# A change to a kernel

A Trainium2 kernel in raw Bass. Each change is traced through the code before it is run; then its result is given, and at the end why.

## The inputs

From the reference program:

~~~python
kernel_name = 'mk_perceiver_d1_seqx_r8_d3f6a2'
~~~

The reference program's inputs, by name, type and shape:

~~~text
x: float32 [1, 128, 512]
ctx_4096: float32 [1, 2048, 512]
mask_BxSxS2_ff0: float32 [1, 128, 2048]
L0_xattn_wq: float32 [512, 4096]
L0_xattn_wk: float32 [512, 1024]
L0_xattn_wv: float32 [512, 1024]
L0_xattn_wo: float32 [4096, 512]
L0_attn_in_proj_w: float32 [18560, 512]
L0_attn_conv_w: float32 [10240, 1, 4]
L0_attn_conv_b: float32 [10240]
L0_attn_dt_bias: float32 [128]
L0_attn_A_log: float32 [128]
L0_attn_D: float32 [128]
L0_attn_norm_weight: float32 [8192]
L0_attn_out_proj_w: float32 [512, 8192]
L0_ffn_weight_quantized: int32 [131072]
L0_ffn_weight_scales: float32 [512, 32]
L0_ffn_weight_zero_points: int32 [512, 32]
L0_ffn_bias: float32 [512]
~~~

## The kernel

This version passes the check below. Parts that the changes do not touch are left out, as marked.

~~~python
from contextlib import ExitStack
import numpy as np
import concourse.bass as bass
from concourse import mybir
F32 = mybir.dt.float32
F32R = mybir.dt.float32r
I32 = mybir.dt.int32
ALU = mybir.AluOpType
ACT = mybir.ActivationFunctionType
X_AXIS = mybir.AxisListType.X
P = 128
DM = 512
KC = DM // P
# ... lines 14 to 19 left out
INTER = 8192
CH = INTER // 512
# ... lines 22 to 30 left out
PAIRS = (slice(0, KC // 2), slice(KC // 2, KC))
HALVES = (slice(0, DM // 2), slice(DM // 2, DM))
# ... lines 33 to 36 left out
def at_least(eng, sem, count):
    if not isinstance(count, int) or count > 0:
        eng.wait_ge(sem, count)
def keep_wait_apart(eng):
    eng.nop(nofuse=True)
def build(nc, x, mask, ctx_t, rope_k_cos, rope_k_sin, rope_q_cos, rope_q_sin, wk, wv, wq, wo, w_dt, w_bc,
          w_hs, w_gate, w_out, conv_w, conv_b, dt_bias, a_log, d_skip, norm_w, q_packed, q_scale, q_zero,
          q_bias, out):
    with ExitStack() as whole:
        def sb(name, shape, dt=F32, scope=whole):
            return scope.enter_context(nc.sbuf_tensor(name, shape, dt))
# ... lines 48 to 52 left out
        xn = sb("xn", [P, DM])
        bias_bc = sb("bias_bc", [P, DM])
        xnT = sb("xnT", [P, KC, P])
        ident = sb("ident", [P, P])
# ... lines 57 to 85 left out
        diagonal.close()
        to_turn = ExitStack()
        rope_a_r = sb("rope_a_r", [P, 2, 512], F32R, to_turn)
        rope_b_r = sb("rope_b_r", [P, 2, 512], F32R, to_turn)
        to_turn.close()
# ... lines 91 to 97 left out
        arriving = ExitStack()
# ... lines 99 to 101 left out
        arriving.close()
# ... lines 103 to 113 left out
        stage = ExitStack()
        ctx_raw = sb("ctx_raw", [P, KB, KC, 512], F32, stage)
        stage.close()
        output = ExitStack()
# ... lines 118 to 120 left out
        output.close()
        turned = ExitStack()
        probs_r = sb("probs_r", [P, HG, SK], F32R, turned)
        diag_lo = probs_r[:, :, 0:P]
        turned.close()
        probs = sb("probs", [P, HG, SK], F32, attn)
        attn.close()
        mam = ExitStack()
        arriving = ExitStack()
        w_gate_sb = sb("w_gate_sb", [P, 2, KC, 512], F32, arriving)
        arriving.close()
        w_gate_lo = sb("w_gate_lo", [P, 2, KC, 512], F32R, mam)
# ... lines 133 to 137 left out
        nw = sb("nw", [P, INTER // P], F32, mam)
# ... lines 139 to 143 left out
        packed = sb("packed", [P, KC, DM // 2], I32, mam)
        second_bc = ExitStack()
        w_bc_sb = sb("w_bc_sb", [P, 2, KC, 512], F32, second_bc)
        second_bc.close()
        w_out_lo = sb("w_out_lo", [P, 2, KC, 512], F32R, mam)
        early = ExitStack()
        digits = sb("digits", [P, KC, DM // 2, 2], I32, early)
# ... lines 151 to 156 stand in the diff
        w_gate_hi = sb("w_gate_hi", [P, KC, 512], F32R, mam)
        pre = ExitStack()
        bc_acc = sb("bc_acc", [P, 4 * BCC, P], F32, pre)
        bc_act = sb("bc_act", [P, 4 * BCC, P], F32, pre)
        pre.close()
        w_out_hi = sb("w_out_hi", [P, 2, KC, 512], F32R, mam)
        xnT_hi = sb("xnT_hi", [P, KC, P], F32R, mam)
        xnT_lo = sb("xnT_lo", [P, KC, P], F32R, mam)
# ... lines 165 to 171 left out
        to_turn = ExitStack()
        y_r = sb("y_r", [P, 2, 512], F32R, to_turn)
        to_turn.close()
        y = sb("y", [P, 2, 512], F32, mam)
        conv = sb("conv", [P, 2, 4, P], F32, mam)
        to_turn = ExitStack()
        hsT_r = sb("hsT_r", [P, 2, 4, P], F32R, to_turn)
        to_turn.close()
        hsT = sb("hsT", [P, 2, 4, P], F32, mam)
        y_gT_hi = sb("y_gT_hi", [P, 4, P], F32R, mam)
        y_gT_lo = sb("y_gT_lo", [P, 4, P], F32R, mam)
# ... lines 183 to 186 left out
        mam.close()
        bank = [whole.enter_context(nc.psum_tensor(f"bank{i}", [P, 512], F32)) for i in range(8)]
        ring_a = bank[0:4]
        ring_b = bank[4:6]
        pv_bank, oq_bank = bank[6], bank[7]
        first_v_bank = [bank[6], oq_bank, ring_a[0], bank[6]]
        first_v = [ctx_raw[:, b, 0, :] for b in range(KB - 1)]
        inv_sum, inv_lo = oq_bank[:, 0:HG], oq_bank[:, HG:2 * HG]
        dt_bank = bank[1]
        bc_bank = [bank[0], bank[2], bank[3], bank[4]]
        last_step_bank = bank[1][:, MH:MH + P]
        same_step_bank = bank[7]
        decay_rows = nc.dram_tensor("decay_rows", (CH, HC * P), F32).ap()
        gm_bank = [bank[1], bank[5]]
        def ygT_bank(t, last_chunk):
            return bank[3] if last_chunk and t >= 2 else bank[4]
        def hs_bank(n, i):
            return bank[6] if isinstance(n, int) and n == 0 and i == 1 else bank[0]
        names = """consts_ready ones_r_ready ident_r_ready x_in mask_in tables_in bias_in wk_in wv_in
            wq_in wo_in out_stored xres_half_added norm_stats norm_agg norm_eps norm_rstd xn_ready xnT_mm xnT_ready
# ... lines 207 to 211 left out
            bcast_mm bcast_ready attn_out_ready oproj_ready res_added small_in dequant_in dt_in gate_in0 gate_in1
            hs_in0 hs_in1 bc_in0 bc_in1 wout_in0 wout_in1 dt_mm dt_step dt_act neg_a a_dt_ready bc_mm bc_tap bc_tap_added bc_conv
            bc_act_ready aT_mm step_decay_ready decay_rows_stored decay_in0 decay_in1 same_step_ready scan_ready g_mm gm_ready
# ... lines 215 to 221 stand in the diff
        ctx_in = [whole.enter_context(nc.semaphore(f"ctx_in{b}")) for b in range(KB)]
        rope_k_in = [whole.enter_context(nc.semaphore(f"rope_k_in{b}")) for b in range(KB)]
        gate_in, hs_in, bc_in, wout_in, decay_in = ([s[f"{n}{i}"] for i in range(2)]
                                                    for n in ("gate_in", "hs_in", "bc_in", "wout_in", "decay_in"))
        block = whole.enter_context(nc.Block())
        @block.sync
        def _(sp):
# ... lines 229 to 236 left out
            for i, two in enumerate(PAIRS):
                sp.dma_start(ctx_raw[:, 0, two, :], ctx_t[:, two, 0:512]).then_inc(first_ctx_in[i], 16)
# ... lines 239 to 273 left out
            for i in range(2):
                sp.dma_start(w_gate_sb[:, i, :, :], w_bc[i]).then_inc(gate_in[i], 16)
            sp.dma_start(w_dt_sb[:, :, :], w_dt).then_inc(s["dt_in"], 16)
            for dst, src in ((dtb_bc, dt_bias), (alog_bc, a_log), (d_bc, d_skip)):
                sp.dma_start(dst[:, :], src.partition_broadcast(P)).then_inc(s["small_in"], 16)
            sp.dma_start(cw[:, :, :], conv_w).then_inc(s["small_in"], 16)
            sp.dma_start(cb[:, :], conv_b).then_inc(s["small_in"], 16)
            sp.dma_start(nw[:, :], norm_w).then_inc(s["small_in"], 16)
# ... lines 282 to 292 left out
            for i in range(2):
                sp.wait_ge(s["bc_mm"], i + 1)
                sp.dma_start(w_gate_sb[:, i, :, :], w_gate[i]).then_inc(gate_in[i], 16)
# ... lines 296 to 301 left out
            def refill(n, i, hs):
# ... lines 303 to 307 left out
                sp.dma_start(w_gate_sb[:, i, :, :], w_gate[c + 2]).then_inc(gate_in[i], 16)
                sp.wait_ge(s["wout_lo_ready"], c + 1)
# ... lines 310 to 314 left out
            with sp.Fori(0, CH // 2 - 2) as n:
                refill(n, 0, True)
                refill(n, 1, True)
            refill(CH // 2 - 2, 0, True)
            refill(CH // 2 - 2, 1, False)
            for i, cols in enumerate(HALVES):
                sp.wait_ge(s["ffn_added"], i + 1)
                sp.dma_start(out[:, cols], xres[:, cols]).then_inc(s["out_stored"], 16)
            sp.wait_ge(s["out_stored"], 32)
        @block.tensor
        def _(pe):
            def pairs(dst, left_hi, left_lo, right_hi, right_lo, first, last):
                pe.matmul(dst, left_hi, right_hi, start=first, stop=False)
                pe.matmul(dst, left_hi, right_lo, start=False, stop=False)
                return pe.matmul(dst, left_lo, right_hi, start=False, stop=last)
            def turn_identity(count, spare):
                for _ in range(count):
                    pe.transpose(spare[:, 0:P], ident[:, :], ident[:, :])
            def transpose_norm(n):
                if n < 3:
                    turn_identity((32, 26)[n - 1], bank[4])
# ... lines 336 to 342 stand in the diff
                if b == 0:
                    pe.wait_ge(s["wk_lo_ready"], g + 1)
                if not first_head(g):
                    pe.wait_ge(s["scores_masked"], HG * KB * g - KB + b + 1)
                for c in range(KC):
                    if first_head(g):
                        pe.wait_ge(s["ctx_lo_ready"], 2 * b + c // 2 + 1 if b < 3 else 7)
                    last = pairs(ring_a[b][:, :], wk_hi[:, c, :], wk_lo[:, c, :],
# ... lines 351 to 353 left out
            def project_q(g):
                if first_head(g):
                    pe.wait_ge(s["qx_lo_ready"], 1)
                for c in range(KC):
                    if first_head(g) and c == 0:
                        pe.wait_ge(s["first_wq_lo"], 1)
                    elif c == (2 if first_head(g) else 0):
                        pe.wait_ge(s["wq_lo_ready"], g + 1)
                    last = pairs(oq_bank[:, :], qx_hi[:, c, :], qx_lo[:, c, :], wqo_hi[:, c, :], wqo_lo[:, c, :],
# ... lines 363 to 380 left out
            def project_v_block(g, b):
# ... lines 382 to 385 left out
                elif b == 2:
                    pe.wait_ge(s["krope_mul"], 1)
                elif b == 3:
                    pe.wait_ge(s["v_copied"], 1)
                dst = first_v_bank[b] if first_head(g) else ring_a[b]
                for c in range(KC):
                    last = pairs(dst[:, :], wv_hi[:, c, :], wv_lo[:, c, :],
# ... lines 393 to 395 left out
            def transpose_v_block(g, b):
# ... lines 397 to 404 left out
                for t in range(4):
                    dst = ring_b[b % 2][:, t * P:(t + 1) * P]
                    if first_head(g):
                        last = pe.transpose(dst, first_v[b][:, t * P:(t + 1) * P], ident[:, :])
# ... lines 409 to 425 left out
            def transpose_probs(g, t, last_head):
# ... lines 427 to 431 left out
                if last_head and t % 4 == 0:
                    pe.wait_ge(s["last_exp"], t // 4 + 1)
# ... lines 434 to 471 left out
            turn_identity(14, bank[4])
# ... lines 473 to 495 left out
            turn_identity(28, bank[4])
            attend(G - 1, True)
            turn_identity(13, bank[4])
            pe.wait_ge(s["wo_lo_ready"], G)
            for dst, cols in zip((oq_bank, bank[0]), HALVES):
                for h in range(HG):
                    pe.wait_ge(s["attn_lo_ready"], G + h // 2)
                    last = pairs(dst[:, 0:DM // 2], attn_hi[:, h, :], attn_lo[:, h, :], wqo_hi[:, h, cols],
                                 wqo_lo[:, h, cols], h == 0, h == HG - 1)
                last.then_inc(s["o_half_mm"], 1)
            transpose_norm(2)
            turn_identity(6, bank[4])
            pe.wait_ge(s["xnT_ready"], 1)
            pe.wait_ge(s["dt_in"], 16)
            for c in range(KC):
                last = pe.matmul(dt_bank[:, 0:MH], xnT[:, c, :], w_dt_sb[:, c, :], start=c == 0, stop=c == KC - 1)
            last.then_inc(s["dt_mm"], 1)
            def project_transposed(dst, w, done):
                for t in range(4):
                    for c in range(KC):
                        last = pe.matmul(dst[:, t * P:(t + 1) * P], w[:, c, t * P:(t + 1) * P], xnT[:, c, :],
                                         start=c == 0, stop=c == KC - 1)
                last.then_inc(done, 1)
            for i in range(BCC):
                ring, sem = (w_gate_sb, gate_in) if i < 2 else (w_bc_sb, bc_in)
                pe.wait_ge(sem[i % 2], 16)
                project_transposed(bc_bank[i], ring[:, i % 2, :, :], s["bc_mm"])
                if i == 1:
                    pe.wait_ge(s["a_dt_ready"], 1)
                    pe.transpose(last_step_bank, a_dt[:, :], ident[:, :]).then_inc(s["aT_mm"], 1)
            def hs_step(n, i):
                pe.wait_ge(hs_in[i], 16 * n + 16)
                if isinstance(n, int) and n == 1 and i == 0:
                    pe.wait_ge(s["hs_conv"], 12)
                elif not (isinstance(n, int) and n == 0):
                    pe.wait_ge(s["hs_conv"], 12 * (2 * n + i))
# ... lines 532 to 556 stand in the diff
                at_least(pe, s["x_ready"], c)
                for t in range(4):
                    last = pe.transpose(bank[3][:, t * P:(t + 1) * P].bitcast(F32R), hsT_r[:, i, t, :], ident_r[:, :])
                last.then_inc(s["hsT_mm"], 1)
            def chunk_step(n, i, first, last_chunk):
                c = 2 * n + i
                if not last_chunk and not (isinstance(n, int) and n == 0):
                    hs_step(n + i, 1 - i)
                if not first:
                    transpose_hs(n, i)
                if first:
# ... lines 568 to 582 stand in the diff
                if first:
                    transpose_hs(n, i)
                    hs_step(1, 0)
                elif isinstance(n, int) and n == 0:
                    turn_identity(13, bank[6])
                pe.wait_ge(s["x_ready"], c + 1)
                pe.wait_ge(s["m_ready"], 2 * c + 2)
                at_least(pe, s["ygT_lo_ready"], 4 * c)
                for h in range(HC):
# ... lines 592 to 601 stand in the diff
                                        y_r[:, i, t * P:(t + 1) * P], ident_r[:, :])
                last.then_inc(s["ygT_mm"], 1)
            pe.wait_ge(s["bc_tap"], 4)
            pe.wait_ge(s["bc_conv"], 4)
# ... lines 606 to 613 left out
            chunk_step(0, 0, True, False)
            chunk_step(0, 1, False, False)
            with pe.Fori(1, CH // 2 - 1) as n:
                chunk_step(n, 0, False, False)
# ... lines 618 to 636 stand in the diff
        @block.scalar
        def _(act):
            def wq_high(g):
                act.wait_ge(s["wq_in"], 16 * (g + 1))
                act.activation(wqo_hi[:, :, :], wqo_raw[:, :, :], ACT.Copy).then_inc(s["wq_hi_ready"], 1)
            def wo_high(g):
                act.wait_ge(s["wo_in"], 16 * (g + 1))
                act.activation(wqo_hi[:, :, :], wqo_raw[:, :, :], ACT.Copy).then_inc(s["wo_hi_ready"], 1)
            def attn_high(g):
                act.wait_ge(s["attn_out_ready"], g + 1)
                act.activation(attn_hi[:, :, :].rearrange("p h t -> p (h t)"), probs[:, 1, 0:512], ACT.Copy)\
                    .then_inc(s["attn_hi_ready"], 1)
            def q_high(g):
                act.wait_ge(s["qT_mm"], g + 1)
                act.activation(qT_hi[:, :, :].rearrange("p h t -> p (h t)"), ring_b[0][:, :], ACT.Copy)\
                    .then_inc(s["qT_hi_ready"], 1)
            def k_high(g, b):
                act.wait_ge(s["krope_add"], KB * g + b + 1)
                act.activation(k_hi[:, b * 512:(b + 1) * 512], rope_a[:, (b + 1) % 2, :], ACT.Copy)\
# ... lines 656 to 663 left out
            def v_copy(g, b):
# ... lines 665 to 668 left out
                act.activation(rope_b[:, b % 2, :], ring_a[b][:, :], ACT.Copy).then_inc(s["v_copied"], 1)
            def v_high(g, b):
                act.wait_ge(s["vT_mm"], KB * g + b + 1)
                act.activation(v_hi[:, 4 * b:4 * b + 4, :].rearrange("p t d -> p (t d)"), ring_b[b % 2][:, :],
                               ACT.Copy).then_inc(s["v_hi_ready"], 1)
            def v_rest(g):
                for b in range(KB - 1):
                    v_high(g, b)
                    if b == 0 and not (isinstance(g, int) and g == 0):
# ... lines 678 to 680 left out
            def last_exp_block(b):
                h, blk = HG - 1, slice(b * 512, (b + 1) * 512)
                act.activation(probs[:, h, blk], probs[:, h, blk], ACT.Exp, bias=neg_max[:, h:h + 1],
                               accum_out=block_max[:, h, b:b + 1]).then_inc(s["last_exp"], 1)
# ... lines 685 to 692 left out
            def pt_high(g, last_head):
                for t in range(KT):
# ... lines 695 to 699 left out
                    act.activation(pt_hi[t % 3], ring_b[(t + 1) % 2][:, :], ACT.Copy).then_inc(s["pt_hi_ready"], 1)
                    if t == sum_steps(last_head)[3]:
                        act.wait_ge(s["bcast_mm"], g + 1)
                        act.activation(probs[:, 2, 0:512], oq_bank[:, :], ACT.Copy).then_inc(s["bcast_ready"], 1)
# ... lines 704 to 710 left out
            act.wait_ge(s["xnT_mm"], 1)
# ... lines 712 to 716 left out
            for two, done in zip(PAIRS, (s["first_wq_hi"], s["wq_hi_ready"])):
                act.activation(wqo_hi[:, two, :], wqo_raw[:, two, :], ACT.Copy).then_inc(done, 1)
# ... lines 719 to 721 left out
            def first_v_copy(b):
                act.wait_ge(s["vproj_ready"], b + 1)
                act.wait_ge(s["ctx_lo_ready"], 2 * b + 2)
                act.activation(first_v[b], first_v_bank[b][:, :], ACT.Copy).then_inc(s["v_copied"], 1)
# ... lines 726 to 742 left out
            act.activation(rope_b[:, 1, :], first_v_bank[KB - 1][:, :], ACT.Copy).then_inc(s["v_copied"], 1)
# ... lines 744 to 756 left out
            for i in range(2):
                act.wait_ge(s["attn_out_ready"], G + i)
                act.activation(attn_hi[:, 2 * i:2 * i + 2, :].rearrange("p h t -> p (h t)"),
                               probs[:, 1, 256 * i:256 * (i + 1)], ACT.Copy).then_inc(s["attn_hi_ready"], 1)
            act.wait_ge(s["xnT_mm"], 2)
            act.activation(xnT[:, :, :].rearrange("p c t -> p (c t)"), oq_bank[:, :], ACT.Copy)\
                .then_inc(s["xnT_ready"], 1)
            act.wait_ge(s["xnT_ready"], 1)
            act.activation(xnT_hi[:, :, :], xnT[:, :, :], ACT.Copy).then_inc(s["xnT_hi_ready"], 1)
# ... lines 766 to 771 left out
            for i in range(BCC):
                act.wait_ge(s["bc_mm"], i + 1)
                for t in range(4):
                    tile = 4 * i + t
                    act.activation(bc_acc[:, tile, :], bc_bank[i][:, t * P:(t + 1) * P], ACT.Identity,
# ... lines 777 to 781 left out
                if i == 2:
                    act.wait_ge(gate_in[0], 32)
                    act.activation(w_gate_hi[:, :, :], w_gate_sb[:, 0, :, :], ACT.Copy)\
                        .then_inc(s["gate_hi_ready"], 1)
# ... lines 786 to 790 left out
            def gate_high(n, i):
                act.wait_ge(gate_in[i], 16 * n + 32)
                act.activation(w_gate_hi[:, :, :], w_gate_sb[:, i, :, :], ACT.Copy).then_inc(s["gate_hi_ready"], 1)
            def out_high(n, i):
                act.wait_ge(wout_in[i], 16 * n + 16)
                if isinstance(n, int) and n == 0:
                    act.wait_ge(s["g_mm"], 1)
                else:
                    act.wait_ge(s["out_mm"], 2 * n + i - 1)
                act.activation(w_out_hi[:, i, :, :], w_out_sb[:, i, :, :], ACT.Copy).then_inc(s["wout_hi_ready"], 1)
            def tap_step(n, i):
                c = 2 * n + i
                act.wait_ge(s["hs_mm"], c + 1)
                if not (isinstance(n, int) and n == 0):
                    act.wait_ge(s["hs_act"], c - 1)
                for t in range(4):
                    act.activation(conv[:, i, t, :], hs_bank(n, i)[:, t * P:(t + 1) * P], ACT.Identity,
                                   bias=cb[:, bass.ds(4 * c + t, 1)],
                                   scale=cw[:, bass.ds(4 * c + t, 1), 3:4].rearrange("p a b -> p (a b)"))\
                        .then_inc(s["hs_tap"], 1)
            def silu_step(n, i):
                c = 2 * n + i
                act.wait_ge(s["hs_conv"], 12 * (c + 1))
                if not (isinstance(n, int) and n == 0):
# ... lines 815 to 817 left out
            def chunk_act(n, i, last_chunk):
                c = 2 * n + i
                out_high(n, i)
                if not last_chunk:
                    tap_step(n + i, 1 - i)
                act.wait_ge(s["gate_mm"], c + 1)
                if not (isinstance(n, int) and n == 0):
# ... lines 825 to 832 stand in the diff
                    at_least(act, s["ms_sum"], n)
                if not (isinstance(n, int) and n == 0 and i == 0):
                    act.wait_ge(s["square_ready"], c)
# ... lines 836 to 844 stand in the diff
            tap_step(0, 0)
            bc_silu(2)
            bc_silu(3)
            silu_step(0, 0)
            chunk_act(0, 0, False)
            chunk_act(0, 1, False)
            with act.Fori(1, CH // 2 - 1) as n:
                chunk_act(n, 0, False)
# ... lines 853 to 864 stand in the diff
                if n > 1:
                    dve.wait_ge(s["xres_half_added"], 2 * (n - 2) + half + 1)
                dve.bn_stats(stats[:, half, :], xres[:, HALVES[half]]).then_inc(s["norm_stats"], 1)
            def layer_norm(n):
# ... lines 869 to 871 left out
                dve.tensor_scalar(xn[:, :], xres[:, :], mean_var[:, 0:1], rstd[:, 0:1], ALU.subtract, ALU.mult)\
                    .then_inc(s["xn_ready"], 1)
            def k_rotate(g, b):
                blk, slot = slice(b * 512, (b + 1) * 512), (b + 1) % 2
                dve.wait_ge(s["kproj_ready"], KB * g + b + 1)
                if b == 0 and not (isinstance(g, int) and g == 0):
# ... lines 878 to 890 left out
            def q_rotate(g):
                dve.wait_ge(s["qproj_ready"], g + 1)
                q = oq_bank[:, :].rearrange("p (h two d) -> p h two d", h=HG, two=2)
                qb = rope_b[:, 0, :].rearrange("p (h two d) -> p h two d", h=HG, two=2)
                cos = cos_q[:, :].unsqueeze(1).broadcast_to([P, 2 * HG, DH // 2])
                sin = sin_q[:, :].unsqueeze(1).broadcast_to([P, HG, DH // 2])
                dve.tensor_tensor(rope_a[:, 0, :].rearrange("p (h d) -> p h d", d=DH // 2),
                                  oq_bank[:, :].rearrange("p (h d) -> p h d", d=DH // 2), cos, ALU.mult)
# ... lines 899 to 903 left out
            def q_low(g):
                dve.wait_ge(s["qT_hi_ready"], g + 1)
                dve.tensor_tensor(qT_lo[:, :, :].rearrange("p h t -> p (h t)"), ring_b[0][:, :],
                                  qT_hi[:, :, :].rearrange("p h t -> p (h t)").bitcast(F32), ALU.subtract)\
# ... lines 908 to 915 left out
            def v_low(g, b):
                dve.wait_ge(s["v_hi_ready"], KB * g + b + 1)
                dve.tensor_tensor(v_lo[:, 4 * b:4 * b + 4, :].rearrange("p t d -> p (t d)"), ring_b[b % 2][:, :],
                                  v_hi[:, 4 * b:4 * b + 4, :].rearrange("p t d -> p (t d)").bitcast(F32),
                                  ALU.subtract).then_inc(s["v_lo_ready"], 1)
# ... lines 921 to 939 left out
            def inverse_sums(g, last_head):
                dve.wait_ge(s["probs_ready"], HG * (g + 1) - last_head)
                if last_head:
                    dve.wait_ge(s["last_exp"], KB)
# ... lines 944 to 975 left out
            def add_out(g):
                dve.wait_ge(s["oproj_ready"], g + 1)
                dve.tensor_tensor(xres[:, :], xres[:, :], oq_bank[:, :], ALU.add).then_inc(s["res_added"], 1)
# ... lines 979 to 1035 left out
            for i in range(2):
                two = slice(256 * i, 256 * (i + 1))
                dve.tensor_tensor(probs[:, 1, two], pv_bank[:, two], probs[:, 2, two], ALU.mult)\
                    .then_inc(s["attn_out_ready"], 1)
            for i in range(2):
                two = slice(2 * i, 2 * i + 2)
# ... lines 1042 to 1045 left out
            for half, src in enumerate((oq_bank, bank[0])):
                cols = HALVES[half]
                dve.wait_ge(s["o_half_mm"], half + 1)
# ... lines 1049 to 1074 left out
            dve.tensor_tensor(xnT_lo[:, :, :], xnT[:, :, :], xnT_hi[:, :, :].bitcast(F32), ALU.subtract)\
# ... lines 1076 to 1098 left out
            dve.tensor_copy(same_step_bank[:, :].rearrange("p (h l) -> p h l", h=4),
                            ident[:, :].unsqueeze(1).broadcast_to([P, 4, P])).then_inc(s["same_step_ready"], 1)
# ... lines 1101 to 1124 left out
            def make_gm():
                dve.wait_ge(s["g_mm"], 1)
                for j in range(2):
                    dve.tensor_tensor(gm_bank[j][:, :].rearrange("p (g l) -> p g l", g=4),
# ... lines 1129 to 1137 stand in the diff
                last.then_inc(s["weights_ready"], 1)
            def ygT_low(n, i, last_chunk=False):
                c = 2 * n + i
# ... lines 1141 to 1148 stand in the diff
                dve.wait_ge(s["hs_tap"], 4 * (c + 1))
                for k in range(1, TAPS):
                    if k > 1:
                        dve.wait_ge(s["hs_conv"], 12 * c + 4 * (k - 1))
                    for t in range(4):
                        w = cw[:, bass.ds(4 * c + t, 1), TAPS - 1 - k:TAPS - k].rearrange("p a b -> p (a b)")
                        dve.scalar_tensor_tensor(conv[:, i, t, k:], hs_bank(n, i)[:, t * P:t * P + P - k], w,
                                                 conv[:, i, t, k:], ALU.mult, ALU.add).then_inc(s["hs_conv"], 1)
            def add_group(n):
                dve.wait_ge(s["out_mm"], 2 * (n + 1))
                dve.wait_ge(s["scale_ready"], n + 1)
                dve.scalar_tensor_tensor(xres[:, :], bank[6][:, :], group_scale[:, 0:1], xres[:, :], ALU.mult, ALU.add)\
                    .then_inc(s["out_added"], 1)
                dve.wait_ge(s["out_added"], n + 1)
            def chunk_dve(n, i, first_group, last_chunk):
                c = 2 * n + i
                next_to_last = isinstance(n, int) and c == CH - 2
# ... lines 1166 to 1168 left out
                hs = bank[3][:, :].rearrange("p (h d) -> p h d", h=HC)
                dve.tensor_tensor(x_dt[:, i, :, :], hs, dt[:, bass.ds(HC * c, HC)].unsqueeze(2)
                                  .broadcast_to([P, HC, PH]), ALU.mult)
                dve.tensor_tensor(x_skip[:, i, :].rearrange("p (h d) -> p h d", h=HC), hs,
                                  d_bc[:, bass.ds(HC * c, HC)].unsqueeze(2).broadcast_to([P, HC, PH]), ALU.mult)\
                    .then_inc(s["x_ready"], 1)
                if last_chunk:
# ... lines 1176 to 1181 left out
                dve.tensor_tensor(bank[4][:, :], bank[4][:, :], x_skip[:, i, :], ALU.add).then_inc(s["y_sum"], 1)
                dve.wait_ge(s["y_sum"], c + 1)
                dve.wait_ge(s["gate_act"], c + 1)
                if not first_group:
                    dve.wait_ge(s["ygT_mm"], c - 1)
# ... lines 1187 to 1193 stand in the diff
                if not next_to_last:
                    ygT_low(n, i, last_chunk)
                    if i == 0 and not first_group:
# ... lines 1197 to 1204 left out
            chunk_dve(0, 1, True, False)
            with dve.Fori(1, CH // 2 - 1) as n:
                chunk_dve(n, 0, False, False)
# ... lines 1208 to 1213 stand in the diff
                dve.wait_ge(s["out_half_mm"], half + 1)
                dve.scalar_tensor_tensor(xres[:, cols], src[:, 0:DM // 2], group_scale[:, 0:1], xres[:, cols],
                                         ALU.mult, ALU.add).then_inc(s["xres_half_added"], 1)
                half_stats(3, half)
# ... lines 1218 to 1220 left out
            dve.tensor_scalar(xn[:, :], xres[:, :], mean_var[:, 0:1], None, ALU.subtract).then_inc(s["xn_ready"], 1)
            dve.wait_ge(s["xn_ready"], 3)
            dve.wait_ge(s["bias_in"], 16)
            dve.tensor_tensor(xres[:, :], xres[:, :], bias_bc[:, :], ALU.add).then_inc(s["ffn_bias"], 1)
            dve.wait_ge(s["ffn_bias"], 1)
            dve.wait_ge(s["norm_rstd"], 3)
            for half, src in enumerate((bank[5], bank[0])):
                cols = HALVES[half]
                dve.wait_ge(s["ffn_mm"], half + 1)
                dve.scalar_tensor_tensor(xres[:, cols], src[:, 0:DM // 2], rstd[:, 0:1], xres[:, cols], ALU.mult,
                                         ALU.add).then_inc(s["ffn_added"], 1)
        @block.gpsimd
        def _(pool):
# ... lines 1234 to 1238 left out
            def split_weight(raw, hi, lo, arrived, hi_done, lo_done, g):
                pool.wait_ge(arrived, 16 * (g + 1))
                keep_wait_apart(pool)
                pool.tensor_copy(hi[:, :, :], raw[:, :, :]).then_inc(hi_done, 1)
                pool.wait_ge(hi_done, g + 1)
                pool.tensor_tensor(lo[:, :, :], raw[:, :, :], hi[:, :, :].bitcast(F32), ALU.subtract)\
                    .then_inc(lo_done, 1)
            def k_low(g):
                for b in range(KB):
                    blk = slice(b * 512, (b + 1) * 512)
                    pool.wait_ge(s["k_hi_ready"], KB * g + b + 1)
                    pool.tensor_tensor(k_lo[:, blk], rope_a[:, (b + 1) % 2, :], k_hi[:, blk].bitcast(F32),
                                       ALU.subtract)\
# ... lines 1252 to 1256 left out
            def wqo_low(hi_ready, done, g):
                pool.wait_ge(hi_ready, g + 1)
                pool.tensor_tensor(wqo_lo[:, :, :], wqo_raw[:, :, :], wqo_hi[:, :, :].bitcast(F32), ALU.subtract)\
# ... lines 1260 to 1264 left out
            pool.affine_select(out=ident[:, :], in_=ones[:, :], compare_op=ALU.is_equal, fill=0.0, base=0,
                               pattern=[[-1, P]], channel_multiplier=1).then_inc(s["consts_ready"], 1)
            pool.wait_ge(s["consts_ready"], 3)
            pool.tensor_copy(ident_r[:, :], ident[:, :]).then_inc(s["ident_r_ready"], 1)
# ... lines 1269 to 1282 left out
            def out_low(n, i):
                pool.wait_ge(s["wout_hi_ready"], 2 * n + i + 1)
                pool.tensor_tensor(w_out_lo[:, i, :, :], w_out_sb[:, i, :, :], w_out_hi[:, i, :, :].bitcast(F32),
                                   ALU.subtract).then_inc(s["wout_lo_ready"], 1)
            def gate_low(n, i):
# ... lines 1288 to 1293 stand in the diff
                pool.wait_ge(s["ms_sum"], n + 1)
                keep_wait_apart(pool)
                pool.tensor_scalar(ms_eps[:, :], ms[:, :], NG / INTER, EPS, ALU.mult, ALU.add)\
                    .then_inc(s["ms_eps_ready"], 1)
                pool.wait_ge(s["ms_eps_ready"], n + 1)
                at_least(pool, s["out_added"], n)
                pool.tensor_tensor(group_scale[:, :], ms_eps[:, :], half_neg[:, :], ALU.pow)\
                    .then_inc(s["scale_ready"], 1)
            pool.wait_ge(s["gate_hi_ready"], 1)
            pool.tensor_tensor(w_gate_lo[:, 0, :, :], w_gate_sb[:, 0, :, :], w_gate_hi[:, :, :].bitcast(F32),
                               ALU.subtract).then_inc(s["first_gate_lo"], 1)
            def chunk_pool(n, i):
# ... lines 1306 to 1312 stand in the diff
            with pool.Fori(1, CH // 2 - 1) as n:
                chunk_pool(n, 0)
                chunk_pool(n, 1)
            chunk_pool(CH // 2 - 1, 0)
            out_low(CH // 2 - 1, 1)
            group_norm(CH // 2 - 1)
# ... lines 1319 to 1328 left out
def kernel(**inputs):
# ... lines 1330 to 1337 left out
    laid = {
# ... lines 1339 to 1345 left out
        "wo": a["L0_xattn_wo"].reshape(G, HG, DH, DM).transpose(0, 2, 1, 3),
# ... lines 1347 to 1350 left out
        "w_out": a["L0_attn_out_proj_w"].T.reshape(CH, 4, P, DM).transpose(0, 2, 1, 3),
# ... lines 1352 to 1357 left out
        "q_packed": a["L0_ffn_weight_quantized"].reshape(KC, P, DM // 2).transpose(1, 0, 2),
# ... lines 1359 to 1367 left out
    args.append(nc.dram_tensor("out_x", (P, DM), F32, kind="ExternalOutput").ap())
    build(nc, *args)
    r = run_bass_kernel_spmd(nc, [arrays], core_ids=[0])
    return r.results[0]["out_x"].reshape(1, P, DM)
~~~

## The check

Each version is built for the chip and then run in the instruction-level simulator with its race detector on. The run must end, and the outputs must be finite and agree with the reference within bounds. A version can fail by a data race, a semaphore race, a deadlock, NaN or inf, wrong values, a read of memory that it has not written, or a refusal by the build. The simulator fills memory that was never written with NaN and refuses most reads of bytes that still belong to an earlier tile.

## Change 1, to the kernel above

~~~diff
--- before.py
+++ after.py
@@ -151,6 +151,10 @@
         early.close()
         wT = sb("wT", [P, KC, DM], F32, mam)
         weights = sb("weights", [P, KC, DM], F32, mam)
+        last_y = ExitStack()
+        y_last_hi = sb("y_last_hi", [P, 4, P], F32R, last_y)
+        y_last_lo = sb("y_last_lo", [P, 4, P], F32R, last_y)
+        last_y.close()
         decay = sb("decay", [P, 2, HC, P], F32, mam)
         step_decay = sb("step_decay", [P, P], F32, mam)
         squares = sb("squares", [P, 512], F32, mam)
@@ -215,7 +219,7 @@
             digits_ready digits_off weights_ready wT_mm wT_ready hs_mm hs_tap hs_conv hs_act hsT_mm x_ready m_ready
             gate_mm gate_act y_mm y_sum y_gated square_ready xnT_hi_ready xnT_lo_ready gate_hi_ready gate_lo_ready
             first_gate_lo wout_hi_ready wout_lo_ready ygT_mm ygT_hi_ready ygT_lo_ready out_mm ms_sum
-            ms_eps_ready scale_ready out_added ffn_mm ffn_bias ffn_added o_half_mm out_half_mm last_exp
+            ms_eps_ready scale_ready out_added ffn_mm ffn_bias ffn_added o_half_mm out_half_mm last_exp last_gate_lo
             last_sum_ready""".split()
         s = {n: whole.enter_context(nc.semaphore(n)) for n in names}
         first_ctx_in = [whole.enter_context(nc.semaphore(f"first_ctx_in{i}")) for i in range(2)]
@@ -336,7 +340,8 @@
                 pe.wait_ge(s["xn_ready"], n)
                 for c in range(KC):
                     last = pe.transpose(oq_bank[:, c * P:(c + 1) * P], xn[:, c * P:(c + 1) * P], ident[:, :])
-                last.then_inc(s["xnT_mm"], 1)
+                    if c == KC - 1 or n == 3 and c == KC // 2 - 1:
+                        last.then_inc(s["xnT_mm"], 1)
             def first_head(g):
                 return isinstance(g, int) and g == 0
             def project_k_block(g, b):
@@ -532,25 +537,26 @@
                 project_transposed(hs_bank(n, i), w_hs_sb[:, i, :, :], s["hs_mm"])
             def out_step(n, i):
                 pe.wait_ge(s["wout_lo_ready"], 2 * n + i + 1)
-                if not (isinstance(n, int) and n == CH // 2 - 1):
-                    pe.wait_ge(s["ygT_lo_ready"], 4 * (2 * n + i + 1))
+                pe.wait_ge(s["ygT_lo_ready"], 4 * (2 * n + i + 1))
                 if i == 0:
                     at_least(pe, s["out_added"], n)
-                if isinstance(n, int) and n == CH // 2 - 1:
-                    for dst, cols in zip((bank[6], bank[0]), HALVES):
-                        for t in range(4):
-                            pe.wait_ge(s["ygT_lo_ready"], 4 * (2 * n + i) + t + 1)
-                            last = pairs(dst[:, 0:DM // 2], y_gT_hi[:, t, :], y_gT_lo[:, t, :], w_out_hi[:, i, t, cols],
-                                         w_out_lo[:, i, t, cols], i == 0 and t == 0, i == 1 and t == 3)
-                        if i == 1:
-                            last.then_inc(s["out_half_mm"], 1)
-                    if i == 0:
-                        last.then_inc(s["out_mm"], 1)
-                    return
                 for t in range(4):
                     last = pairs(bank[6][:, :], y_gT_hi[:, t, :], y_gT_lo[:, t, :], w_out_hi[:, i, t, :],
                                  w_out_lo[:, i, t, :], i == 0 and t == 0, i == 1 and t == 3)
                 last.then_inc(s["out_mm"], 1)
+            def last_out(i, half):
+                n = CH // 2 - 1
+                hi, lo = ((y_gT_hi, y_gT_lo), (y_last_hi, y_last_lo))[i]
+                dst, cols = (bank[6], bank[0])[half], HALVES[half]
+                pe.wait_ge(s["wout_lo_ready"], 2 * n + i + 1)
+                if i == 0 and half == 0:
+                    pe.wait_ge(s["out_added"], n)
+                for t in range(4):
+                    pe.wait_ge(s["ygT_lo_ready"], 4 * (2 * n + i) + t + 1)
+                    last = pairs(dst[:, 0:DM // 2], hi[:, t, :], lo[:, t, :], w_out_hi[:, i, t, cols],
+                                 w_out_lo[:, i, t, cols], i == 0 and t == 0, i == 1 and t == 3)
+                if i == 1:
+                    last.then_inc(s["out_half_mm"], 1)
             def transpose_hs(n, i):
                 c = 2 * n + i
                 pe.wait_ge(s["hs_act"], c + 1)
@@ -568,15 +574,21 @@
                     pe.wait_ge(s["xnT_lo_ready"], 1)
                     pe.wait_ge(s["first_gate_lo"], 1)
                 elif last_chunk:
-                    pe.wait_ge(gate_in[i], 16 * n + 32)
+                    pe.wait_ge(s["gate_hi_ready"], CH)
                 else:
                     pe.wait_ge(s["gate_lo_ready"], c)
                 at_least(pe, s["gate_act"], c)
-                for k in range(KC):
-                    if last_chunk:
-                        last = pe.matmul(bank[2][:, :], xnT[:, k, :], w_gate_sb[:, i, k, :], start=k == 0,
+                if last_chunk:
+                    for k in range(KC):
+                        pe.matmul(bank[2][:, :], xnT_hi[:, k, :], w_gate_hi[:, k, :], start=k == 0, stop=False)
+                        pe.matmul(bank[2][:, :], xnT_lo[:, k, :], w_gate_hi[:, k, :], start=False, stop=False)
+                    for k in range(KC):
+                        if k % 2 == 0:
+                            pe.wait_ge(s["last_gate_lo"], k // 2 + 1)
+                        last = pe.matmul(bank[2][:, :], xnT_hi[:, k, :], w_gate_lo[:, i, k, :], start=False,
                                          stop=k == KC - 1)
-                    else:
+                else:
+                    for k in range(KC):
                         last = pairs(bank[2][:, :], xnT_hi[:, k, :], xnT_lo[:, k, :], w_gate_hi[:, k, :],
                                      w_gate_lo[:, i, k, :], k == 0, k == KC - 1)
                 last.then_inc(s["gate_mm"], 1)
@@ -592,10 +604,12 @@
                     last = pe.matmul(bank[4][:, h * PH:(h + 1) * PH], decay[:, i, h, :], x_dt[:, i, h, :],
                                      start=True, stop=True)
                 last.then_inc(s["y_mm"], 1)
-                if not first:
+                if last_chunk:
+                    last_out(0, 0)
+                elif first:
+                    turn_identity(12, bank[3])
+                else:
                     out_step(n + i - 1, 1 - i)
-                if first or last_chunk:
-                    turn_identity(12, bank[1] if last_chunk else bank[3])
                 pe.wait_ge(s["y_gated"], c + 1)
                 for t in range(4):
                     last = pe.transpose(ygT_bank(t, last_chunk)[:, t * P:(t + 1) * P].bitcast(F32R),
@@ -618,19 +632,21 @@
                 chunk_step(n, 1, False, False)
             chunk_step(CH // 2 - 1, 0, False, False)
             chunk_step(CH // 2 - 1, 1, False, True)
-            out_step(CH // 2 - 1, 1)
+            last_out(0, 1)
+            last_out(1, 0)
+            last_out(1, 1)
             def transpose_weights(c):
                 for o in range(KC):
                     last = pe.transpose(bank[1 + c][:, o * P:(o + 1) * P], weights[:, o, c * P:(c + 1) * P],
                                         ident[:, :])
                 last.then_inc(s["wT_mm"], 1)
-            pe.wait_ge(s["weights_ready"], 1)
+            pe.wait_ge(s["weights_ready"], 2)
             for c in range(KC):
                 transpose_weights(c)
             transpose_norm(3)
-            pe.wait_ge(s["xnT_ready"], 2)
             for dst, cols in zip((bank[5], bank[0]), HALVES):
                 for c in range(KC):
+                    pe.wait_ge(s["xnT_ready"], 2 + c // 2)
                     pe.wait_ge(s["wT_ready"], c + 1)
                     last = pe.matmul(dst[:, 0:DM // 2], xnT[:, c, :], wT[:, c, cols], start=c == 0, stop=c == KC - 1)
                 last.then_inc(s["ffn_mm"], 1)
@@ -825,8 +841,7 @@
                     act.wait_ge(s["y_gated"], c - 1)
                 act.activation(gate[:, i, :], bank[2][:, :], ACT.Silu).then_inc(s["gate_act"], 1)
                 if not last_chunk:
-                    if not (isinstance(n, int) and c == CH - 2):
-                        gate_high(n + i, 1 - i)
+                    gate_high(n + i, 1 - i)
                     silu_step(n + i, 1 - i)
                 act.wait_ge(s["y_gated"], c + 1)
                 if i == 0:
@@ -836,9 +851,10 @@
                 act.activation(squares[:, :], y[:, i, :], ACT.Square, accum_out=square_sum[:, i:i + 1])\
                     .then_inc(s["square_ready"], 1)
                 act.wait_ge(s["ygT_mm"], c + 1)
-                at_least(act, s["out_mm"], c)
+                if not last_chunk:
+                    at_least(act, s["out_mm"], c)
                 for t in range(4):
-                    act.activation(y_gT_hi[:, t, :], ygT_bank(t, last_chunk)[:, t * P:(t + 1) * P], ACT.Identity,
+                    act.activation((y_last_hi if last_chunk else y_gT_hi)[:, t, :], ygT_bank(t, last_chunk)[:, t * P:(t + 1) * P], ACT.Identity,
                                    scale=nw[:, bass.ds(4 * c + t, 1)]).then_inc(s["ygT_hi_ready"], 1)
             bc_silu(0)
             bc_silu(1)
@@ -853,12 +869,16 @@
                 chunk_act(n, 1, False)
             chunk_act(CH // 2 - 1, 0, False)
             chunk_act(CH // 2 - 1, 1, True)
-            for c in range(KC):
+            def wT_copy(c):
                 act.wait_ge(s["wT_mm"], c + 1)
                 act.activation(wT[:, c, :], bank[1 + c][:, :], ACT.Copy).then_inc(s["wT_ready"], 1)
-            act.wait_ge(s["xnT_mm"], 3)
-            act.activation(xnT[:, :, :].rearrange("p c t -> p (c t)"), oq_bank[:, :], ACT.Copy)\
-                .then_inc(s["xnT_ready"], 1)
+            for c in range(KC - 1):
+                wT_copy(c)
+            for half, cols in enumerate(HALVES):
+                act.wait_ge(s["xnT_mm"], 3 + half)
+                act.activation(xnT[:, PAIRS[half], :].rearrange("p c t -> p (c t)"), oq_bank[:, cols], ACT.Copy)\
+                    .then_inc(s["xnT_ready"], 1)
+            wT_copy(KC - 1)
         @block.vector
         def _(dve):
             def half_stats(n, half):
@@ -1129,9 +1149,9 @@
                                       gm_bank[j][:, :].rearrange("p (g l) -> p g l", g=4),
                                       upper[:, :].unsqueeze(1).broadcast_to([P, 4, P]), ALU.mult)\
                         .then_inc(s["gm_ready"], 1)
-            def scale_weights():
+            def scale_weights(rows):
                 dve.wait_ge(s["digits_off"], KC)
-                for o in range(KC):
+                for o in rows:
                     last = dve.tensor_tensor(weights[:, o, :].rearrange("p (g k) -> p g k", g=QG),
                                              weights[:, o, :].rearrange("p (g k) -> p g k", g=QG),
                                              scale_sb[:, o, :].unsqueeze(2).broadcast_to([P, QG, DM // QG]), ALU.mult)
@@ -1141,8 +1161,9 @@
                 for t in range(4):
                     if last_chunk or t == 0:
                         dve.wait_ge(s["ygT_hi_ready"], 4 * c + (2 * (t // 2 + 1) if last_chunk else 4))
-                    dve.scalar_tensor_tensor(y_gT_lo[:, t, :], ygT_bank(t, last_chunk)[:, t * P:(t + 1) * P],
-                                             nw[:, bass.ds(4 * c + t, 1)], y_gT_hi[:, t, :].bitcast(F32),
+                    hi, lo = (y_last_hi, y_last_lo) if last_chunk else (y_gT_hi, y_gT_lo)
+                    dve.scalar_tensor_tensor(lo[:, t, :], ygT_bank(t, last_chunk)[:, t * P:(t + 1) * P],
+                                             nw[:, bass.ds(4 * c + t, 1)], hi[:, t, :].bitcast(F32),
                                              ALU.mult, ALU.subtract).then_inc(s["ygT_lo_ready"], 1)
             def conv_step(n, i):
                 c = 2 * n + i
@@ -1187,7 +1208,7 @@
                     dve.wait_ge(s["square_ready"], c - 1)
                 dve.tensor_tensor(y[:, i, :], bank[4][:, :], gate[:, i, :], ALU.mult).then_inc(s["y_gated"], 1)
                 if last_chunk:
-                    scale_weights()
+                    scale_weights(range(KC // 2))
                 else:
                     scan_decay(n + i, 1 - i)
                     decay_products(n + i, 1 - i)
@@ -1208,6 +1229,7 @@
                 chunk_dve(n, 1, False, False)
             chunk_dve(CH // 2 - 1, 0, False, False)
             chunk_dve(CH // 2 - 1, 1, False, True)
+            scale_weights(range(KC // 2, KC))
             dve.wait_ge(s["scale_ready"], CH // 2)
             for half, src in enumerate((bank[6], bank[0])):
                 cols = HALVES[half]
@@ -1288,6 +1310,11 @@
                 pool.wait_ge(s["gate_hi_ready"], 2 * n + i + 1)
                 pool.tensor_tensor(w_gate_lo[:, i, :, :], w_gate_sb[:, i, :, :], w_gate_hi[:, :, :].bitcast(F32),
                                    ALU.subtract).then_inc(s["gate_lo_ready"], 1)
+            def last_gate_low():
+                pool.wait_ge(s["gate_hi_ready"], CH)
+                for two in PAIRS:
+                    pool.tensor_tensor(w_gate_lo[:, 1, two, :], w_gate_sb[:, 1, two, :],
+                                       w_gate_hi[:, two, :].bitcast(F32), ALU.subtract).then_inc(s["last_gate_lo"], 1)
             def group_norm(n):
                 pool.wait_ge(s["square_ready"], 2 * (n + 1))
                 pool.tensor_tensor(ms[:, :], square_sum[:, 0:1], square_sum[:, 1:2], ALU.add).then_inc(s["ms_sum"], 1)
@@ -1306,7 +1333,9 @@
                 if i == 0 and not (isinstance(n, int) and n == 0):
                     group_norm(n - 1)
                 out_low(n, i)
-                if not (isinstance(n, int) and 2 * n + i == CH - 2):
+                if isinstance(n, int) and 2 * n + i == CH - 2:
+                    last_gate_low()
+                else:
                     gate_low(n + i, 1 - i)
             chunk_pool(0, 0)
             chunk_pool(0, 1)
~~~

### Trace

1. The diff, in order.
 - `y_last_hi`, `y_last_lo` (2048 B each per partition) are allocated in `last_y`, which closes before `decay` is allocated.
 - New semaphore `last_gate_lo`.
 - `transpose_norm(3)` increments `xnT_mm` twice, with output in `oq_bank` (bank 7).
 - `out_step` loses its last-group branch. `last_out(i, half)` replaces it, on banks 6 and 0.
 - The last gate product becomes a hi/lo split, in bank 2.
 - The identity filler in bank 1 goes and `last_out(0, 0)` takes its place. Three `last_out` calls follow the last chunk.
 - `weights_ready` is awaited at 2, and `xnT_ready` at `2 + c // 2`.
 - ACT calls `gate_high` for chunk 15 too, drops the `out_mm` wait in the last chunk and writes `y_last_hi`. `wT_copy(3)` moves behind two half copies of `xnT`.
 - DVE splits `scale_weights` and writes `y_last_lo`. Pool gains `last_gate_low`.

2. Can the `y_last` pair damage live bytes? It starts where `decay` starts and spans 4096 B. `decay` holds two chunk slots, and chunk 15 uses slot 1. ACT writes `y_last_hi` after `act.wait_ge(s["ygT_mm"], c + 1)`, which is 16. PE reaches that increment only after `last.then_inc(s["y_mm"], 1)` of chunk 15, so every `decay` read by PE, in either slot, is earlier in its program. The Trainium skill's TensorE page has matmuls complete in program order. The products that filled the slots are ordered by `m_ready`. DVE writes `y_last_lo` only after `ygT_hi_ready` of chunk 15. No scan follows, since the last chunk takes the `scale_weights` branch. The bytes are free, and each half is written before `last_out(1, ·)` reads it behind `ygT_lo_ready` 61 to 64.

3. Does any wait on `out_mm` starve, now that chunks 14 and 15 no longer increment it? Chunks 0 to 13 give 14. `out_high(7, 1)` waits for 14+1-1 = 14. `add_group(6)` waits for 14. The former wait for 15 in the last chunk is removed; it protected `y_gT_hi`, which that chunk no longer writes. The printed waits are met.

4. `last_out(0, 0)` opens bank 6 behind `out_added` 7, supplied by group 6, and waits `ygT_lo_ready` 57 to 60 for chunk 14. The old branch waited for the same values at the same place. Bank 0 opens in `last_out(0, 1)`, later than before; its former contents, `hs` of chunk 15, were consumed before `x_ready` 16. The two accumulations lie in different banks, and the transposes between them go to banks 4 and 3, so no start flag clears another group's bits. `last_out(1, half)` continues each with start false and ends it with stop true at t = 3. `out_half_mm` reaches 1 and 2.

5. Gate counts: `gate_hi_ready` gets 1 from the preamble and 15 from chunks 0 to 14, giving 16 = CH. `gate_high(7, 1)` waits `gate_in[1]` at 16*7+32 = 144. Slot 1 receives the bc load, gate 1 and gates 3, 5, ..., 15: nine loads, 144. ACT overwrites `w_gate_hi` after `gate_mm` 15, when the chunk 14 product has finished with it. That product needed `gate_lo_ready` 14, so Pool has also finished reading the old high part.

6. `w_gate_sb` and `w_gate_lo` share bytes, because `arriving` closes before `w_gate_lo` is allocated. Is the in-place subtraction of slot 1 safe? ACT has read the raw slot before `gate_hi_ready` 16, Pool reads and writes the same elements, and PE now reads only `w_gate_lo` after `last_gate_lo` 1 (k = 0, 1) and 2 (k = 2, 3). Nobody reads raw slot 1 afterwards. The three products match `pairs`; start is true only at the first matmul (k = 0) and stop at the last. Values agree.

7. Is there a cycle through Pool? Before `last_gate_low` it runs `group_norm(6)` (`square_ready` 14) and `out_low(7, 0)` (`wout_hi_ready` 15). ACT supplies the latter after `out_mm` 13, issued in chunk 13. None needs the chunk 15 gate product, so there is no cycle.

8. `scale_weights` increments once per call, giving 1 then 2, and PE waits for 2. The second call follows the last `ygT_low` and needs nothing from PE. Banks 1 to 4, which the weight transposes overwrite, are free: `ygT_lo_ready` 64 covers 3 and 4, `gate_act` 16 (through `y_gated`) covers 2, and the `m_ready` chain covers 1.

9. Norm counts: `c == KC - 1 or n == 3 and c == KC // 2 - 1` gives `xnT_mm` 1, 2, then 3 at c = 1 and 4 at c = 3. ACT waits `3 + half`. `xnT_ready` becomes 2 and 3, and PE waits 2, 2, 3, 3. `wT_copy(3)` comes after both halves, while PE transposes all weights and norm blocks before it needs `wT_ready` 4. The counts hold.

10. What does PE do while ACT makes the first half copy? PE writes `oq_bank[:, c * P:(c + 1) * P]` for c = 0, 1 and increments `xnT_mm` to 3. With no wait between, it goes on to c = 2, 3 at columns 256 to 511 of the same bank 7. ACT, released by `act.wait_ge(s["xnT_mm"], 3 + half)` with half = 0, reads `oq_bank[:, cols]`, columns 0 to 255 of bank 7, on all 128 partitions. The bytes are disjoint. The bank and all four quadrants are shared. The Trainium skill's PSUM page states that a TensorE write and a ScalarE read in one bank and quadrant at once raise a collision, disjoint columns included, and can spoil the read.

11. Could another line order them? ACT has `wT_copy(2)` in front, released by `wT_mm` 3, an increment made before the `xn` transposes; it says nothing about c = 2 or 3. PE's next wait, `xnT_ready`, comes after all four transposes. The first-half read is unordered with the last two transposes. By contrast, `ygT_bank` puts t >= 2 in bank 3 and t < 2 in bank 4 for the last chunk, where DVE starts after only two ACT reads. That handoff keeps the engines in separate banks; this one does not. The old code waited for a single increment after c = 3.

12. Weighing: the overlay, gate split, deferred outputs and semaphore totals all close. The PE write against the ACT read in bank 7 stays open on every schedule, because no semaphore separates them, and ACT is likely idle and ready when the first half is signalled. Nothing else fails earlier. The forecast is a PSUM bank conflict at the third norm's transpose, reported as a data race.

Verdict before the run: it fails with a data race (chance of passing: 14 in 100).

### Result

The version failed with a data race.

~~~text
PsumBankConflict: PSUM bank conflict (core 0): Activation READ(bank7) and the earlier PE WRITE(bank7) both use PSUM bank 7, partitions 0-31, and nothing orders them: the earlier instruction is PE instruction #3597 and engine Activation is only synchronized with PE instructions through #3595.
Prior Instruction I-1850 :  PE Matmult out=[dt.float32@bank7_set+384:[[512, 128], [1, 128]]] in=[dt.float32@ident_set:[[128, 128], [1, 128]], dt.float32@xn_set+384:[[512, 128], [1, 128]]] start_tensor_calc=True stop_tensor_calc=True is_transpose=True tile_size=(128, 128) tile_position=(0, 0)  update:S[xnT_mm]++1
Current Instruction I-2489 : ACT Activation wait:S[xnT_mm]>=3 out=[dt.float32@xnT_set:[[512, 128], [1, 256]]] in=[dt.float32@bank7_set:[[512, 128], [1, 256]], 0, 1, 0] func=ActivationFunctionType.Copy  update:S[xnT_ready]++1
~~~

## Trying a fix

Steps 10 and 11 found this fault. PE #3597 is the c = 3 transpose (`bank7_set+384`), carrying `xnT_mm` 4; ACT waits only for 3, which covers PE through #3595, c = 1. The new mid-loop increment exposes it. The second pair needs another bank; bank 6 is free behind `xn_ready` 3.

~~~diff
--- before.py
+++ after.py
@@ -340,5 +340,6 @@
                 pe.wait_ge(s["xn_ready"], n)
                 for c in range(KC):
-                    last = pe.transpose(oq_bank[:, c * P:(c + 1) * P], xn[:, c * P:(c + 1) * P], ident[:, :])
+                    dst = bank[6] if n == 3 and c >= KC // 2 else oq_bank
+                    last = pe.transpose(dst[:, c * P:(c + 1) * P], xn[:, c * P:(c + 1) * P], ident[:, :])
                     if c == KC - 1 or n == 3 and c == KC // 2 - 1:
                         last.then_inc(s["xnT_mm"], 1)
@@ -877,5 +878,6 @@
             for half, cols in enumerate(HALVES):
                 act.wait_ge(s["xnT_mm"], 3 + half)
-                act.activation(xnT[:, PAIRS[half], :].rearrange("p c t -> p (c t)"), oq_bank[:, cols], ACT.Copy)\
+                src = (oq_bank, bank[6])[half]
+                act.activation(xnT[:, PAIRS[half], :].rearrange("p c t -> p (c t)"), src[:, cols], ACT.Copy)\
                     .then_inc(s["xnT_ready"], 1)
             wT_copy(KC - 1)
~~~

ACT reads bank 7 while PE writes bank 6, then reads bank 6 while PE writes bank 5. DVE's last read of bank 6 precedes `half_stats(3, ...)` and so `xn_ready` 3, which PE awaits. Columns, counts and space stay unchanged. The remaining risk is a second fault in the last steps, such as a left-out use of bank 6 or a hidden race, but the printed chains close. Chance of passing: 90 in 100.

The patched version passed the check.

The run confirms the cure in the simulator; the patched version was not run on a chip. While ACT may read bank 7, PE writes `bank[6]`, and both half copies and both `xnT_mm` increments stay, so nothing of the change is given up and no order is added. It takes up `bank[6]`, free by then.

## Why change 1 failed

The deciding rule is in the Trainium skill's PSUM page: two engines on one bank and quadrant must be ordered, whatever columns they touch. Before the change, the one increment after the last transpose, awaited ahead of a single whole-bank copy, supplied that order.

A chip would be harmed if the accesses overlap: the page reports a `PSUM_COLLISION` error and wrong data for colliding reads. No chip run of this kernel is shown.

The trace in hindsight. The forecast was right. Step 10 decided it, and step 11 excluded an ordering through `wT_copy(2)`. One slip, in step 3: "chunks 14 and 15 no longer increment it". The old branch incremented `out_mm` only under `if i == 0`, so only chunk 14's increment was removed; chunk 15 gave `out_half_mm`. The total of 14 from chunks 0 to 13 stands, as do 16 for `gate_hi_ready` and 144 for the gate load. Step 2 on `decay` and the `m_ready` claims of steps 2 and 8 lean partly on left-out lines. The patched version keeps the overlay, the gate split and the deferred outputs, so those doubts are settled for the simulator.

To carry over. When one completion signal is split so that a reader on another engine starts on the first half, check that the producer's remaining PSUM writes go to another bank or quadrant, or are ordered after that read; disjoint columns of one bank are not enough.
